# A change to a kernel

A Trainium2 kernel in raw Bass. Each change is traced through the code before it is run; then its result is given, and at the end why.

## The inputs

From the reference program:

~~~python
kernel_name = 'mk_dlrm_tower_d1_rec_r8_dc2d2c'
~~~

The reference program's inputs, by name, type and shape:

~~~text
r_dense: float32 [512, 128]
ids: int32 [512, 26]
tbl_0: float32 [1250, 128]
tbl_1: float32 [125000, 128]
tbl_2: float32 [1250, 128]
tbl_3: float32 [1250, 128]
tbl_4: float32 [1000, 128]
tbl_5: float32 [1250, 128]
tbl_6: float32 [1250, 128]
tbl_7: float32 [1000, 128]
tbl_8: float32 [1000, 128]
tbl_9: float32 [1250, 128]
tbl_10: float32 [1250, 128]
tbl_11: float32 [1000, 128]
tbl_12: float32 [1000, 128]
tbl_13: float32 [12500, 128]
tbl_14: float32 [1250, 128]
tbl_15: float32 [1000, 128]
tbl_16: float32 [1250, 128]
tbl_17: float32 [1250, 128]
tbl_18: float32 [1250, 128]
tbl_19: float32 [12500, 128]
tbl_20: float32 [1000, 128]
tbl_21: float32 [1000, 128]
tbl_22: float32 [1000, 128]
tbl_23: float32 [12500, 128]
tbl_24: float32 [1250, 128]
tbl_25: float32 [1000, 128]
W_top1: float32 [479, 512]
b_top1: float32 [512]
W_top2: float32 [512, 256]
b_top2: float32 [256]
W_top3: float32 [256, 1]
~~~

## The kernel

This version passes the check below.

~~~python
from contextlib import ExitStack
import concourse.bass as bass
from concourse import mybir
VOCABS = [1250, 125000, 1250, 1250, 1000, 1250, 1250, 1000, 1000, 1250, 1250, 1000, 1000, 12500, 1250, 1000,
          1250, 1250, 1250, 12500, 1000, 1000, 1000, 12500, 1250, 1000]
P = 128
B = 512
F = len(VOCABS)
HOT = [4, 7, 8, 11, 12, 15, 20, 21, 22, 25]
GATHERED = [f for f in range(F) if f not in HOT]
NH, NG = len(HOT), len(GATHERED)
V = F + 1
KH = 8
HP = P
KD = 6
RAW = 4
HALF = 64
TILE = 2 * HALF
TILES = B // TILE
LAST = TILES - 1
HALVES = B // HALF
CHUNKS = B * NG // P
GROUP = 4
GROUPS = CHUNKS // GROUP
QUAD = 32
PER = HALF // 4
RUN = 2
TWICE = range(10, 16)
EXTRA = len(TWICE)
SIZE = V + EXTRA
SLOTS = 5
EARLY = 3
QUAD_FIRST = (0, 5, 17, 22)
SMALL = ((2, 11), (3, 14))
MIDDLE = range(10, 18)
LATE = [first + slot for first in QUAD_FIRST for slot in range(EARLY, SLOTS)]
DENSE = 24
HOT_AT = [v for v in range(V) if v not in MIDDLE and v not in LATE and v != DENSE]
H1, H2 = 512, 256
N1, N2 = H1 // P, H2 // P
BANK = 512
SCALAR_GROUPS = (0, 1, 2, 3, 4, 6, 8, 13, 14)
WARM = (8, 10)
def emptied_by_scalar(groups):
    return sum(g in SCALAR_GROUPS for g in range(groups))
def program(nc, table, ids_and_base, dense_t, hot_table, hot_ids, w1_pairs, w1_dense, b1, w2, b2, w3, y):
    f32, f32r, i32, u32 = mybir.dt.float32, mybir.dt.float32r, mybir.dt.int32, mybir.dt.uint32
    ALU = mybir.AluOpType
    ACT = mybir.ActivationFunctionType
    with ExitStack() as ctx:
        def sb(name, shape, dt=f32):
            return ctx.enter_context(nc.sbuf_tensor(name, shape, dt))
        def ps(name, shape):
            return ctx.enter_context(nc.psum_tensor(name, shape, f32))
        def sem(name):
            return ctx.enter_context(nc.semaphore(name))
        ids_sb = sb("ids_sb", [P, 2, CHUNKS], i32)
        rows = sb("rows", [P, CHUNKS], i32)
        gathered = sb("gathered", [P, CHUNKS, P])
        ident = sb("ident", [P, P])
        pick = sb("pick", [P, NH], f32r)
        hot_sb = sb("hot_sb", [HP, RAW, KH, P])
        hot_high = sb("hot_high", [HP, 2, KH, P], f32r)
        hot_low = sb("hot_low", [HP, 2, KH, P], f32r)
        hot_ids_sb = sb("hot_ids_sb", [NH, B], i32)
        hot_ids_r = sb("hot_ids_r", [P, B], f32r)
        hot_rows = sb("hot_rows", [HP, KH])
        onehot = sb("onehot", [HP, 2, KH, B], f32r)
        distance = sb("distance", [HP, KH - KD, B])
        dense_sb = sb("dense_sb", [P, B])
        vecs = sb("vecs", [P, B // RUN, SIZE, RUN])
        pairs = sb("pairs", [P, TILES, SLOTS, TILE])
        w1p_sb = sb("w1p_sb", [P, SLOTS, H1])
        w1d_sb = sb("w1d_sb", [P, H1])
        b1_sb = sb("b1_sb", [P, N1])
        w2_sb = sb("w2_sb", [P, N1, H2])
        b2_sb = sb("b2_sb", [P, N2])
        w3_sb = sb("w3_sb", [P, N2])
        h1_sb = sb("h1_sb", [P, N1, TILE])
        h2_sb = sb("h2_sb", [P, 2, N2, TILE])
        y_sb = sb("y_sb", [1, B])
        found = ps("found", [P, 2, BANK])
        turned = ps("turned", [P, 2, BANK])
        early = ps("early", [P, 2, BANK])
        layers = ps("layers", [P, 2, BANK])
        def dots(half):
            bank = (early, found)[half % 4 // 2][:, half % 2, :]
            return bank.rearrange("p (g c) -> p g c", c=QUAD)
        late_dots = early[:, 0, 0:len(LATE) * PER].rearrange("p (q c g) -> p q c g", q=4, g=PER)
        h1_ps = [[layers[:, i // 2, i % 2 * TILE:(i % 2 + 1) * TILE] for i in range(N1)] for t in range(LAST)]
        h1_ps.append([early[:, 1, 0:TILE], layers[:, 0, 0:TILE], layers[:, 1, 0:TILE], layers[:, 0, TILE:2 * TILE]])
        h2_ps = [[layers[:, 1, (2 + o) * TILE:(3 + o) * TILE] for o in range(N2)] for t in range(LAST)]
        h2_ps.append([found[:, o, 0:TILE] for o in range(N2)])
        y_ps = [layers[0:1, 0, 2 * TILE:3 * TILE] for t in range(LAST)] + [turned[0:1, 1, 0:TILE]]
        whole = vecs[:, :, :, :]
        def vec_ap(sample, position, dims):
            start = whole.offset + (sample // RUN * SIZE + EXTRA + position) * RUN + sample % RUN
            return bass.AP(whole.tensor, start, [whole.ap[0]] + dims)
        def rows_of(sample):
            return vec_ap(sample, -EXTRA, [[RUN, QUAD]])
        def all_of(sample):
            return vec_ap(sample, 0, [[RUN, V]])
        def late_of(sample):
            return vec_ap(sample, LATE[0], [[17 * RUN, 2], [5 * RUN, 2], [RUN, 2]])
        def one_vector(position, first, n):
            return vecs[:, first // RUN:(first + n) // RUN, EXTRA + position, :]
        def middle_part(half, position, n):
            return vec_ap(half * HALF, position, [[SIZE * RUN, HALF // RUN], [RUN, n], [1, RUN]])
        def late_part(half, a):
            return vec_ap(half * HALF, LATE[4 * a], [[SIZE * RUN, HALF // RUN], [5 * RUN, 2], [RUN, 2], [1, RUN]])
        def turned_part(group, first, dims, bank=None):
            bank = turned[:, group % 2 if bank is None else bank, first * HALF:BANK]
            return bass.AP(bank.tensor, bank.offset, [bank.ap[0], [RUN, HALF // RUN]] + dims + [[1, RUN]])
        ids_in = sem("ids_in")
        dense_in = sem("dense_in")
        dense_out = sem("dense_out")
        hot_in = [sem(f"hot_in{f}") for f in range(NH)]
        hot_ids_in = sem("hot_ids_in")
        w1d_in = sem("w1d_in")
        w1_in = sem("w1_in")
        w2_in = sem("w2_in")
        small_in = sem("small_in")
        ident_zero = sem("ident_zero")
        ident_ready = sem("ident_ready")
        hot_rows_ready = sem("hot_rows_ready")
        hot_ids_zero = sem("hot_ids_zero")
        late_zero = sem("late_zero")
        rows_ready = sem("rows_ready")
        landed = [sem(f"landed{c}") for c in range(CHUNKS)]
        pick_ready = sem("pick_ready")
        ids_spread = sem("ids_spread")
        high_ready = sem("high_ready")
        low_ready = sem("low_ready")
        onehot_dve = sem("onehot_dve")
        distance_ready = sem("distance_ready")
        onehot_act = sem("onehot_act")
        found_ready = sem("found_ready")
        found_out = sem("found_out")
        rest_ready = sem("rest_ready")
        rest_out = sem("rest_out")
        turned_ready = sem("turned_ready")
        vecs_dve = sem("vecs_dve")
        vecs_act = sem("vecs_act")
        dots_ready = sem("dots_ready")
        late_ready = sem("late_ready")
        base_dve = sem("base_dve")
        base_act = sem("base_act")
        pairs_dve = sem("pairs_dve")
        pairs_act = sem("pairs_act")
        late_dve = sem("late_dve")
        late_act = sem("late_act")
        h1_first = sem("h1_first")
        h1_second = sem("h1_second")
        h1_last = sem("h1_last")
        h1_act = sem("h1_act")
        h1_dve = sem("h1_dve")
        h2_ready = sem("h2_ready")
        h2_act = sem("h2_act")
        h2_dve = sem("h2_dve")
        y_sum = sem("y_sum")
        y_out = sem("y_out")
        stored = sem("stored")
        def empty_turned(copy, group):
            half = group // 2
            if group % 2 == 0:
                copy(middle_part(half, -EXTRA, EXTRA), turned_part(group, 0, [[HALF, EXTRA]]))
                return copy(middle_part(half, MIDDLE[0], len(MIDDLE)), turned_part(group, 0, [[HALF, len(MIDDLE)]]))
            copy(late_part(half, 0), turned_part(group, 0, [[2 * HALF, 2], [HALF, 2]]))
            return copy(late_part(half, 1), turned_part(group, 4, [[2 * HALF, 2], [HALF, 2]]))
        def lift(engine, copy, half, quads, base_done, done):
            tile = half // 2
            src = dots(half)
            n = SLOTS if half < HALVES - 1 else EARLY
            def samples(j):
                at = half % 2 * HALF + j * PER
                return slice(at, at + PER)
            for q in (2, 3, 0, 1):
                for j in quads:
                    cols = src[QUAD * j:QUAD * (j + 1), :, QUAD_FIRST[q]:QUAD_FIRST[q] + n]
                    last = copy(pairs[QUAD * q:QUAD * (q + 1), tile, 0:n, samples(j)], cols.rearrange("p g t -> p t g"))
                if q == 3:
                    last.then_inc(base_done, 1)
            engine.wait_ge(base_done, half + 1)
            for q, first in SMALL:
                for j in quads:
                    cols = src[QUAD * j:QUAD * j + EXTRA, :, first:first + EARLY]
                    last = copy(pairs[QUAD * q:QUAD * q + EXTRA, tile, 0:EARLY, samples(j)],
                                cols.rearrange("p g t -> p t g"))
            last.then_inc(done, 1)
        def lift_late(copy, quads):
            for q in range(4):
                for j in quads:
                    dst = pairs[QUAD * q:QUAD * (q + 1), LAST, EARLY:SLOTS, HALF + j * PER:HALF + (j + 1) * PER]
                    last = copy(dst, late_dots[QUAD * j:QUAD * (j + 1), q, :, :])
            return last
        block = ctx.enter_context(nc.Block())
        @block.sync
        def _(sp):
            sp.dma_start(ids_sb[:, :, :], ids_and_base).then_inc(ids_in, 16)
            for f in range(NH):
                if f >= RAW:
                    sp.wait_ge(low_ready, f - RAW + 1)
                sp.dma_start(hot_sb[:, f % RAW, :, :], hot_table[:, f, :, :]).then_inc(hot_in[f], 16)
                if f == 0:
                    sp.dma_start(dense_sb[:, :], dense_t).then_inc(dense_in, 16)
                    sp.dma_start(w1d_sb[:, :], w1_dense).then_inc(w1d_in, 16)
            sp.dma_start(w1p_sb[:, :, :], w1_pairs).then_inc(w1_in, 16)
            sp.dma_start(b1_sb[:, :], b1).then_inc(small_in, 16)
            sp.dma_start(w2_sb[:, :, :], w2).then_inc(w2_in, 16)
            sp.dma_start(b2_sb[:, :], b2).then_inc(small_in, 16)
            sp.dma_start(w3_sb[:, :], w3).then_inc(small_in, 16)
            sp.wait_ge(y_out, TILES)
            sp.dma_start(y, y_sb[:, :]).then_inc(stored, 16)
            sp.wait_ge(stored, 16)
        @block.gpsimd
        def _(pool):
            nc.gpsimd.memset(ident[:, :], 0.0).then_inc(ident_zero, 1)
            pool.wait_ge(ident_zero, 1)
            nc.gpsimd.affine_select(out=ident[:, :], in_=ident[:, :], compare_op=ALU.not_equal, fill=1.0,
                                    base=0, pattern=[[-1, P]], channel_multiplier=1).then_inc(ident_ready, 1)
            nc.gpsimd.iota(hot_rows[:, :], [[1, KH]], base=0, channel_multiplier=KH,
                           allow_small_or_imprecise_dtypes=True).then_inc(hot_rows_ready, 1)
            pool.wait_ge(rows_ready, 1)
            for c in range(CHUNKS):
                nc.gpsimd.indirect_dma_start(
                    gathered[:, c, :], None, table,
                    bass.IndirectOffsetOnAxis(rows[:, c:c + 1].bitcast(u32), 0),
                ).then_inc(landed[c], 16)
        @block.tensor
        def _(pe):
            def spread_ids(f, bank):
                chosen = pick[:, f:f + 1].to_broadcast([P, HP])
                nc.tensor.matmul(bank, chosen, hot_ids_r[:, :], start=True, stop=True).then_inc(ids_spread, 1)
            def high_part(f, first, n):
                for k in range(KH):
                    parts = f + (1 if f == NH - 1 and first else 0)
                    if k in (0, KD // 2):
                        pe.wait_ge(onehot_dve, 2 * parts + (1 if k == 0 else 2))
                    if k == KD:
                        pe.wait_ge(onehot_act, parts + 1)
                    nc.tensor.matmul(found[:, f % 2, first:first + n], hot_high[:, f % 2, k, :],
                                     onehot[:, f % 2, k, first:first + n], start=k == 0, stop=False)
            def low_part(f, first, n):
                for k in range(KH):
                    last = nc.tensor.matmul(found[:, f % 2, first:first + n], hot_low[:, f % 2, k, :],
                                            onehot[:, f % 2, k, first:first + n], start=False, stop=k == KH - 1)
                return last
            def look_up(f, n):
                if f >= 2:
                    pe.wait_ge(found_out, f - 1)
                pe.wait_ge(high_ready, f + 1)
                high_part(f, 0, n)
                if f + 2 < NH:
                    spread_ids(f + 2, early[:, f % 2, :])
                pe.wait_ge(low_ready, f + 1)
                low_part(f, 0, n).then_inc(found_ready, 1)
            def rest(f):
                high_part(f, B // 2, B // 2)
                low_part(f, B // 2, B // 2).then_inc(rest_ready, 1)
            def emptied(groups):
                pe.wait_ge(vecs_act, emptied_by_scalar(groups))
                if groups > emptied_by_scalar(groups):
                    pe.wait_ge(vecs_dve, groups - emptied_by_scalar(groups))
            def turn(group):
                if group >= 2:
                    emptied(group - 1)
                for c in range(group * GROUP, (group + 1) * GROUP):
                    pe.wait_ge(landed[c], 16)
                    at = c % GROUP * P
                    last = nc.tensor.transpose(turned[:, group % 2, at:at + P], gathered[:, c, :], ident[:, :])
                last.then_inc(turned_ready, 1)
            def turn_last():
                emptied(GROUPS - 1)
                for c in range(CHUNKS - GROUP, CHUNKS):
                    pe.wait_ge(landed[c], 16)
                    at = c % 2 * P
                    bank = 1 if c < CHUNKS - 2 else 0
                    last = nc.tensor.transpose(turned[:, bank, at:at + P], gathered[:, c, :], ident[:, :])
                    if c == CHUNKS - 3:
                        last.then_inc(turned_ready, 1)
                last.then_inc(turned_ready, 1)
            def dot_products(half, first=0, n=PER):
                if first == 0:
                    emptied(2 * half + 2 if half < HALVES - 1 else 2 * half + 1)
                    if half >= 4:
                        pe.wait_ge(pairs_dve, half - 3)
                        pe.wait_ge(pairs_act, half - 3)
                bank = dots(half)
                for g in range(first, first + n):
                    for j in range(4):
                        s = half * HALF + j * PER + g
                        last = nc.tensor.matmul(bank[QUAD * j:QUAD * (j + 1), g, 0:V], rows_of(s), all_of(s),
                                                start=True, stop=True)
                if first + n == PER:
                    last.then_inc(dots_ready, 1)
            def late_dot_products(first, n):
                if first == 0:
                    pe.wait_ge(vecs_act, emptied_by_scalar(GROUPS) + 1)
                    pe.wait_ge(vecs_dve, GROUPS - emptied_by_scalar(GROUPS))
                for g in range(first, first + n):
                    for j in range(4):
                        s = (HALVES - 1) * HALF + j * PER + g
                        out = late_dots[QUAD * j:QUAD * (j + 1), :, :, g].rearrange("p q c -> p (q c)")
                        last = nc.tensor.matmul(out, rows_of(s), late_of(s), start=True, stop=True)
                if first + n == PER:
                    last.then_inc(late_ready, 1)
            def dense_part(t, i, start=True):
                nc.tensor.matmul(h1_ps[t][i], w1d_sb[:, i * P:(i + 1) * P], dense_sb[:, t * TILE:(t + 1) * TILE],
                                 start=start, stop=False, skip_group_check=True)
            def pairs_part(t, i, slots):
                for s in slots:
                    last = nc.tensor.matmul(h1_ps[t][i], w1p_sb[:, s, i * P:(i + 1) * P], pairs[:, t, s, :],
                                            start=False, stop=s == SLOTS - 1, skip_group_check=True)
                return last
            def lifted(halves):
                pe.wait_ge(pairs_dve, halves)
                pe.wait_ge(pairs_act, halves)
            def first_layer(t, i):
                if t:
                    if i < 2:
                        pe.wait_ge(h1_act, t)
                    else:
                        pe.wait_ge(h1_dve, t)
                        pe.wait_ge(h2_dve, t)
                    if t >= 2 and i < 2:
                        pe.wait_ge(y_out, t - 1)
                    dense_part(t, i)
                lifted(2 * t + 2)
                last = pairs_part(t, i, range(SLOTS))
                if i == 1:
                    last.then_inc(h1_first, 1)
                if i == 3:
                    last.then_inc(h1_second, 1)
            def second_part(t, o, i):
                return nc.tensor.matmul(h2_ps[t][o], w2_sb[:, i, o * P:(o + 1) * P], h1_sb[:, i, :],
                                        start=i == 0, stop=i == N1 - 1)
            def second_layer(t):
                pe.wait_ge(h1_act, t + 1)
                pe.wait_ge(h1_dve, t + 1)
                for o in range(N2):
                    for i in range(N1):
                        last = second_part(t, o, i)
                last.then_inc(h2_ready, 1)
            def third_layer(t):
                if 0 < t < LAST:
                    pe.wait_ge(y_out, t)
                if t < LAST:
                    pe.wait_ge(h1_act, min(t + 2, LAST))
                else:
                    pe.wait_ge(h2_act, 1)
                if t < LAST:
                    pe.wait_ge(h2_dve, t + 1)
                nc.tensor.matmul(y_ps[t], w3_sb[:, 0:1], h2_sb[:, t % 2, 0, :], start=True, stop=False)
                if t == LAST:
                    pe.wait_ge(h2_dve, t + 1)
                nc.tensor.matmul(y_ps[t], w3_sb[:, 1:2], h2_sb[:, t % 2, 1, :], start=False, stop=True).then_inc(y_sum, 1)
            def warm_up(n):
                for _ in range(n):
                    nc.tensor.transpose(turned[:, 0, 0:P], ident[:, :], ident[:, :])
            pe.wait_ge(ident_ready, 1)
            warm_up(WARM[0])
            pe.wait_ge(pick_ready, 1)
            spread_ids(0, early[:, 0, :])
            spread_ids(0, found[:, 1, :])
            spread_ids(1, early[:, 1, :])
            spread_ids(1, turned[:, 1, :])
            warm_up(WARM[1])
            for f in range(NH - 2):
                look_up(f, B)
                if f == 0:
                    pe.wait_ge(dense_in, 16)
                    pe.wait_ge(w1d_in, 16)
                if f < N1:
                    dense_part(0, f, start=f % 2 == 0)
                if f >= 2:
                    turn(f - 2)
            look_up(NH - 2, B // 2)
            turn(NH - 4)
            look_up(NH - 1, B // 2)
            pe.wait_ge(dense_out, 1)
            pe.wait_ge(found_out, NH)
            dot_products(0)
            rest(NH - 2)
            pe.wait_ge(onehot_dve, 2 * NH + 2)
            dot_products(1)
            rest(NH - 1)
            pe.wait_ge(rest_out, 1)
            dot_products(2, 0, PER // 2)
            turn(7)
            pe.wait_ge(w1_in, 16)
            first_layer(0, 2)
            dot_products(2, PER // 2, PER // 2)
            turn(8)
            first_layer(0, 3)
            turn(9)
            pe.wait_ge(rest_out, 2)
            dot_products(3, 0, PER // 2)
            first_layer(0, 0)
            first_layer(0, 1)
            dot_products(3, PER // 2, PER // 2)
            turn(10)
            pe.wait_ge(w2_in, 16)
            second_layer(0)
            dot_products(4, 0, PER // 2)
            turn(11)
            first_layer(1, 0)
            dot_products(4, PER // 2, PER // 2)
            first_layer(1, 1)
            turn(12)
            dot_products(5, 0, PER // 2)
            first_layer(1, 2)
            first_layer(1, 3)
            dot_products(5, PER // 2, PER // 2)
            turn(13)
            second_layer(1)
            dot_products(6, 0, PER // 2)
            pe.wait_ge(small_in, 48)
            third_layer(0)
            dot_products(6, PER // 2, PER // 2)
            first_layer(2, 2)
            turn(14)
            first_layer(2, 0)
            dense_part(LAST, 0)
            dot_products(7, 0, PER // 2)
            first_layer(2, 1)
            first_layer(2, 3)
            turn_last()
            dot_products(7, PER // 2, PER // 2)
            third_layer(1)
            second_layer(2)
            late_dot_products(0, PER // 2)
            lifted(2 * TILES)
            pairs_part(LAST, 0, range(EARLY))
            third_layer(2)
            dense_part(LAST, 2)
            late_dot_products(PER // 2, PER // 2)
            pe.wait_ge(y_out, LAST)
            dense_part(LAST, 1)
            dense_part(LAST, 3, start=False)
            pairs_part(LAST, 1, range(EARLY))
            pairs_part(LAST, 2, range(EARLY))
            pairs_part(LAST, 3, range(EARLY))
            pe.wait_ge(late_dve, 1)
            pe.wait_ge(late_act, 1)
            for i in (1, 3, 0, 2):
                pairs_part(LAST, i, range(EARLY, SLOTS)).then_inc(h1_last, 1)
            for i in (1, 0, 3, 2):
                if i % 2 == 0:
                    pe.wait_ge(h1_act, LAST + 1 + i // 2)
                else:
                    pe.wait_ge(h1_dve, LAST + 1 + i // 2)
                for o in range(N2):
                    second = nc.tensor.matmul(h2_ps[LAST][o], w2_sb[:, i, o * P:(o + 1) * P], h1_sb[:, i, :],
                                              start=i == 1, stop=i == 2)
            second.then_inc(h2_ready, 1)
            third_layer(LAST)
        @block.vector
        def _(dve):
            copy = nc.vector.tensor_copy
            def compare(f, first, n_samples):
                n = KD // 2
                for k in (0, n):
                    nc.vector.tensor_tensor(
                        onehot[:, f % 2, k:k + n, first:first + n_samples],
                        early[:, f % 2, first:first + n_samples].unsqueeze(1).to_broadcast([HP, n, n_samples]),
                        hot_rows[:, k:k + n].unsqueeze(2).to_broadcast([HP, n, n_samples]), ALU.is_equal,
                    ).then_inc(onehot_dve, 1)
            def one_hot(f, n_samples):
                if f >= 2:
                    dve.wait_ge(distance_ready, f + 1)
                    dve.wait_ge(found_ready, f - 1)
                else:
                    dve.wait_ge(ids_spread, 1 + 2 * f)
                compare(f, 0, n_samples)
                dve.wait_ge(high_ready, f + 1)
                nc.vector.tensor_tensor(hot_low[:, f % 2, :, :], hot_sb[:, f % RAW, :, :],
                                        hot_high[:, f % 2, :, :].bitcast(f32), ALU.subtract).then_inc(low_ready, 1)
            def keep_rest(f, n):
                dve.wait_ge(rest_ready, n)
                copy(one_vector(HOT_AT[f], B // 2, B // 2),
                     found[:, f % 2, B // 2:B].rearrange("p (n r) -> p n r", r=RUN)).then_inc(rest_out, 1)
            def vectors(group):
                dve.wait_ge(turned_ready, group + 1)
                empty_turned(copy, group).then_inc(vecs_dve, 1)
            def late_vectors():
                dve.wait_ge(turned_ready, GROUPS + 1)
                dve.wait_ge(dots_ready, HALVES)
                copy(late_part(HALVES - 1, 1), turned_part(GROUPS - 1, 0, [[2 * HALF, 2], [HALF, 2]], 0)).then_inc(vecs_dve, 1)
            def products(half):
                dve.wait_ge(dots_ready, half + 1)
                lift(dve, copy, half, (0, 1), base_dve, pairs_dve)
            def rectify(t, i):
                return nc.vector.tensor_scalar(h1_sb[:, i, :], h1_ps[t][i], b1_sb[:, i:i + 1], 0.0, ALU.add, ALU.max)
            def hidden(t):
                dve.wait_ge(h1_second, t + 1)
                rectify(t, 2)
                rectify(t, 3).then_inc(h1_dve, 1)
            def second_hidden(t, outputs):
                dve.wait_ge(h2_ready, t + 1)
                for o in outputs:
                    last = nc.vector.tensor_scalar(h2_sb[:, t % 2, o, :], h2_ps[t][o], b2_sb[:, o:o + 1], 0.0,
                                                   ALU.add, ALU.max)
                last.then_inc(h2_dve, 1)
            nc.vector.memset(hot_ids_r[:, :].bitcast(f32), 0.0).then_inc(hot_ids_zero, 1)
            for a in range(2):
                nc.vector.memset(late_part(HALVES - 1, a), 0.0).then_inc(late_zero, 1)
            dve.wait_ge(ids_in, 16)
            nc.vector.tensor_tensor(rows[:, :], ids_sb[:, 0, :], ids_sb[:, 1, :], ALU.add).then_inc(rows_ready, 1)
            dve.wait_ge(hot_rows_ready, 1)
            for f in range(NH):
                one_hot(f, B if f < NH - 1 else B // 2)
            dve.wait_ge(dense_in, 16)
            copy(one_vector(DENSE, 0, B), dense_sb[:, :].rearrange("p (n r) -> p n r", r=RUN)).then_inc(dense_out, 1)
            compare(NH - 1, B // 2, B // 2)
            vectors(5)
            products(0)
            keep_rest(NH - 2, 1)
            products(1)
            vectors(7)
            keep_rest(NH - 1, 2)
            products(2)
            vectors(9)
            dve.wait_ge(small_in, 48)
            hidden(0)
            products(3)
            vectors(10)
            vectors(11)
            second_hidden(0, range(N2))
            products(4)
            vectors(12)
            hidden(1)
            products(5)
            second_hidden(1, range(N2))
            products(6)
            hidden(2)
            late_vectors()
            products(7)
            second_hidden(2, range(N2))
            dve.wait_ge(late_ready, 1)
            lift_late(copy, (0, 1)).then_inc(late_dve, 1)
            for i in (1, 3):
                dve.wait_ge(h1_last, 2)
                rectify(LAST, i).then_inc(h1_dve, 1)
            second_hidden(LAST, (1,))
        @block.scalar
        def _(act):
            def copy(dst, src):
                return nc.scalar.activation(dst, src, ACT.Copy)
            def distances(f, bank):
                act.wait_ge(ids_spread, 2 + 2 * f if f < 2 else f + 3)
                if f:
                    act.wait_ge(onehot_act, f)
                for k in range(KD, KH):
                    last = nc.scalar.activation(distance[:, k - KD, :], bank, ACT.Abs,
                                                bias=hot_rows[:, k:k + 1], scale=-1.0)
                last.then_inc(distance_ready, 1)
            def one_hot(f, first=0, n=B):
                if f >= 2:
                    act.wait_ge(found_ready, f - 1)
                act.wait_ge(distance_ready, f + 1)
                nc.scalar.activation(onehot[:, f % 2, KD:KH, first:first + n], distance[:, :, first:first + n], ACT.Relu,
                                     bias=1.0, scale=-1.0).then_inc(onehot_act, 1)
            def high(f):
                act.wait_ge(hot_in[f], 16)
                if f >= 2:
                    act.wait_ge(found_ready, f - 1)
                copy(hot_high[:, f % 2, :, :], hot_sb[:, f % RAW, :, :]).then_inc(high_ready, 1)
            def keep_found(f, n):
                act.wait_ge(found_ready, f + 1)
                copy(one_vector(HOT_AT[f], 0, n),
                     found[:, f % 2, 0:n].rearrange("p (n r) -> p n r", r=RUN)).then_inc(found_out, 1)
            def vectors(group):
                act.wait_ge(turned_ready, group + 1)
                empty_turned(copy, group).then_inc(vecs_act, 1)
            def late_vectors():
                act.wait_ge(turned_ready, GROUPS)
                act.wait_ge(dots_ready, HALVES)
                copy(late_part(HALVES - 1, 0), turned_part(GROUPS - 1, 0, [[2 * HALF, 2], [HALF, 2]])).then_inc(vecs_act, 1)
            def products(half):
                act.wait_ge(dots_ready, half + 1)
                lift(act, copy, half, (2, 3), base_act, pairs_act)
            def rectify(t, i):
                return nc.scalar.activation(h1_sb[:, i, :], h1_ps[t][i], ACT.Relu, bias=b1_sb[:, i:i + 1])
            def hidden(t):
                act.wait_ge(h1_first, t + 1)
                rectify(t, 0)
                rectify(t, 1).then_inc(h1_act, 1)
            def result(t):
                act.wait_ge(y_sum, t + 1)
                copy(y_sb[0:1, t * TILE:(t + 1) * TILE], y_ps[t]).then_inc(y_out, 1)
            act.dma_start(hot_ids_sb[:, :], hot_ids).then_inc(hot_ids_in, 16)
            act.wait_ge(ident_ready, 1)
            copy(pick[:, :], ident[:, 0:NH])
            act.wait_ge(hot_ids_in, 16)
            act.wait_ge(hot_ids_zero, 1)
            copy(hot_ids_r[0:NH, :], hot_ids_sb[:, :]).then_inc(pick_ready, 1)
            act.wait_ge(hot_rows_ready, 1)
            distances(0, found[:, 1, :])
            high(0)
            one_hot(0)
            distances(1, turned[:, 1, :])
            for f in range(NH):
                if f + 1 < NH:
                    high(f + 1)
                    one_hot(f + 1, 0, B if f + 1 < NH - 1 else B // 2)
                if f >= 1:
                    keep_found(f - 1, B if f < NH - 1 else B // 2)
                if f >= 3 and f - 3 in SCALAR_GROUPS:
                    vectors(f - 3)
                if f + 2 < NH:
                    distances(f + 2, early[:, f % 2, :])
            keep_found(NH - 1, B // 2)
            one_hot(NH - 1, B // 2, B // 2)
            products(0)
            products(1)
            vectors(8)
            products(2)
            act.wait_ge(small_in, 48)
            hidden(0)
            products(3)
            products(4)
            hidden(1)
            vectors(13)
            products(5)
            result(0)
            vectors(14)
            products(6)
            hidden(2)
            late_vectors()
            products(7)
            result(1)
            result(2)
            act.wait_ge(late_ready, 1)
            lift_late(copy, (2, 3)).then_inc(late_act, 1)
            for i in (0, 2):
                act.wait_ge(h1_last, 3 + i // 2)
                rectify(LAST, i).then_inc(h1_act, 1)
            act.wait_ge(h2_ready, LAST + 1)
            nc.scalar.activation(h2_sb[:, LAST % 2, 0, :], h2_ps[LAST][0], ACT.Relu, bias=b2_sb[:, 0:1]).then_inc(h2_act, 1)
            result(LAST)
def kernel(**inputs):
    import numpy as np
    import concourse.bacc as bacc
    from concourse.bass_utils import run_bass_kernel_spmd
    x = {name: np.asarray(a) for name, a in inputs.items()}
    def chunked(a):
        by_half = a.reshape(HALVES, HALF, NG).transpose(0, 2, 1)
        return by_half.reshape(CHUNKS, P).T
    first = np.cumsum([0] + [VOCABS[f] for f in GATHERED[:-1]]).astype(np.int32)
    w1 = x["W_top1"]
    ref_number = [0] * V
    for fields, positions in ((HOT, HOT_AT), (GATHERED, list(MIDDLE) + LATE)):
        for f, v in zip(fields, positions):
            ref_number[v] = f + 1
    pair_row = {pair: r for r, pair in enumerate(zip(*np.triu_indices(V, k=1)))}
    row_vector = list(TWICE) + list(range(QUAD - EXTRA))
    w1_pairs = np.zeros((P, SLOTS, H1), w1.dtype)
    placed = set()
    for slot in reversed(range(SLOTS)):
        for quad, first_column in enumerate(QUAD_FIRST):
            small = dict(SMALL).get(quad) if slot < EARLY else None
            for row, n in enumerate(row_vector):
                m = first_column + slot if small is None or row >= EXTRA else small + slot
                pair = tuple(sorted((ref_number[n], ref_number[m])))
                if n != m and pair not in placed:
                    placed.add(pair)
                    w1_pairs[QUAD * quad + row, slot] = w1[pair_row[pair]]
    assert len(placed) == V * F // 2
    n_pairs = V * F // 2
    hot_table = np.zeros((HP * KH, NH, P), w1.dtype)
    for i, f in enumerate(HOT):
        hot_table[:VOCABS[f], i] = x[f"tbl_{f}"]
    arrays = {
        "table": np.concatenate([x[f"tbl_{f}"] for f in GATHERED]),
        "ids_and_base": np.ascontiguousarray(
            np.stack([chunked(x["ids"][:, GATHERED]), chunked(np.tile(first, (B, 1)))], axis=1)),
        "dense_t": np.ascontiguousarray(x["r_dense"].T),
        "hot_table": np.ascontiguousarray(hot_table.reshape(HP, KH, NH, P).transpose(0, 2, 1, 3)),
        "hot_ids": np.ascontiguousarray(x["ids"][:, HOT].T),
        "w1_pairs": w1_pairs,
        "w1_dense": np.ascontiguousarray(w1[n_pairs:]),
        "b1": np.ascontiguousarray(x["b_top1"].reshape(N1, P).T),
        "w2": np.ascontiguousarray(x["W_top2"].reshape(N1, P, H2).transpose(1, 0, 2)),
        "b2": np.ascontiguousarray(x["b_top2"].reshape(N2, P).T),
        "w3": np.ascontiguousarray(x["W_top3"].reshape(N2, P).T),
    }
    nc = bacc.Bacc("TRN2", target_bir_lowering=False, num_devices=1)
    aps = [nc.dram_tensor(name, a.shape, mybir.dt.from_np(a.dtype), kind="ExternalInput").ap()
           for name, a in arrays.items()]
    y = nc.dram_tensor("y", (1, B), mybir.dt.float32, kind="ExternalOutput").ap()
    program(nc, *aps, y)
    r = run_bass_kernel_spmd(nc, [arrays], core_ids=[0])
    return r.results[0]["y"].reshape(B, 1)
~~~

## The check

Each version is built for the chip and then run in the instruction-level simulator with its race detector on. The run must end, and the outputs must be finite and agree with the reference within bounds. A version can fail by a data race, a semaphore race, a deadlock, NaN or inf, wrong values, a read of memory that it has not written, or a refusal by the build. The simulator fills memory that was never written with NaN and refuses most reads of bytes that still belong to an earlier tile. The race detector takes semaphore waits and drains, with what follows from them, as order. Queue order serves between TensorE's matmuls and transposes, except in the row-tile case below; on another engine it does not order a compute instruction's write after an earlier compute instruction's read, whatever the distance. It also counts as data races, when nothing orders them, two engines on one PSUM bank and 32-partition quadrant, reads included; two matmuls from different row tiles of one tiling mode into one bank and quadrant; and two Pool instructions in which different Q7 cores both read or both write the same 16 partitions, the cores being counted from each operand's start partition. A wait on an engine's compute instruction covers its earlier compute instructions. Most reads of SBUF or PSUM bytes last written under another tensor's name are refused, padding included.

## Change 1, to the kernel above

~~~diff
--- before.py
+++ after.py
@@ -39,10 +39,10 @@
 H1, H2 = 512, 256
 N1, N2 = H1 // P, H2 // P
 BANK = 512
-SCALAR_GROUPS = (0, 1, 2, 3, 4, 6, 8, 13, 14)
+VECTOR_GROUPS = (8, 9, 12, 15)
 WARM = (8, 10)
 def emptied_by_scalar(groups):
-    return sum(g in SCALAR_GROUPS for g in range(groups))
+    return sum(g not in VECTOR_GROUPS for g in range(groups))
 def program(nc, table, ids_and_base, dense_t, hot_table, hot_ids, w1_pairs, w1_dense, b1, w2, b2, w3, y):
     f32, f32r, i32, u32 = mybir.dt.float32, mybir.dt.float32r, mybir.dt.int32, mybir.dt.uint32
     ALU = mybir.AluOpType
@@ -327,10 +327,7 @@
                     dense_part(t, i)
                 lifted(2 * t + 2)
                 last = pairs_part(t, i, range(SLOTS))
-                if i == 1:
-                    last.then_inc(h1_first, 1)
-                if i == 3:
-                    last.then_inc(h1_second, 1)
+                last.then_inc(h1_first if i < 2 else h1_second, 1)
             def second_part(t, o, i):
                 return nc.tensor.matmul(h2_ps[t][o], w2_sb[:, i, o * P:(o + 1) * P], h1_sb[:, i, :],
                                         start=i == 0, stop=i == N1 - 1)
@@ -381,70 +378,70 @@
             pe.wait_ge(found_out, NH)
             dot_products(0)
             rest(NH - 2)
+            turn(7)
             pe.wait_ge(onehot_dve, 2 * NH + 2)
             dot_products(1)
-            rest(NH - 1)
             pe.wait_ge(rest_out, 1)
             dot_products(2, 0, PER // 2)
-            turn(7)
+            rest(NH - 1)
+            dot_products(2, PER // 2, PER // 2)
             pe.wait_ge(w1_in, 16)
-            first_layer(0, 2)
-            dot_products(2, PER // 2, PER // 2)
-            turn(8)
+            first_layer(0, 0)
             first_layer(0, 3)
-            turn(9)
             pe.wait_ge(rest_out, 2)
             dot_products(3, 0, PER // 2)
-            first_layer(0, 0)
+            turn(8)
+            first_layer(0, 2)
+            turn(9)
+            dot_products(3, PER // 2, PER // 2)
             first_layer(0, 1)
-            dot_products(3, PER // 2, PER // 2)
-            turn(10)
+            dot_products(4, 0, PER // 2)
             pe.wait_ge(w2_in, 16)
             second_layer(0)
-            dot_products(4, 0, PER // 2)
+            dot_products(4, PER // 2, PER // 2)
+            first_layer(1, 0)
+            turn(10)
+            first_layer(1, 1)
             turn(11)
-            first_layer(1, 0)
-            dot_products(4, PER // 2, PER // 2)
-            first_layer(1, 1)
-            turn(12)
-            dot_products(5, 0, PER // 2)
             first_layer(1, 2)
             first_layer(1, 3)
-            dot_products(5, PER // 2, PER // 2)
-            turn(13)
-            second_layer(1)
-            dot_products(6, 0, PER // 2)
             pe.wait_ge(small_in, 48)
             third_layer(0)
+            dot_products(5)
+            turn(12)
+            second_layer(1)
+            first_layer(2, 0)
+            first_layer(2, 1)
+            turn(13)
+            first_layer(2, 3)
+            first_layer(2, 2)
+            dot_products(6, 0, PER // 2)
+            third_layer(1)
             dot_products(6, PER // 2, PER // 2)
-            first_layer(2, 2)
             turn(14)
-            first_layer(2, 0)
-            dense_part(LAST, 0)
-            dot_products(7, 0, PER // 2)
-            first_layer(2, 1)
-            first_layer(2, 3)
+            second_layer(2)
+            dot_products(7)
+            third_layer(2)
             turn_last()
-            dot_products(7, PER // 2, PER // 2)
-            third_layer(1)
-            second_layer(2)
-            late_dot_products(0, PER // 2)
-            lifted(2 * TILES)
-            pairs_part(LAST, 0, range(EARLY))
-            third_layer(2)
-            dense_part(LAST, 2)
-            late_dot_products(PER // 2, PER // 2)
             pe.wait_ge(y_out, LAST)
             dense_part(LAST, 1)
             dense_part(LAST, 3, start=False)
+            late_dot_products(0, PER // 2)
+            dense_part(LAST, 0)
+            dense_part(LAST, 2)
+            late_dot_products(PER // 2, PER // 2)
+            lifted(2 * TILES)
             pairs_part(LAST, 1, range(EARLY))
-            pairs_part(LAST, 2, range(EARLY))
             pairs_part(LAST, 3, range(EARLY))
+            pairs_part(LAST, 0, range(EARLY))
             pe.wait_ge(late_dve, 1)
             pe.wait_ge(late_act, 1)
+            pairs_part(LAST, 1, range(EARLY, SLOTS)).then_inc(h1_last, 1)
+            pairs_part(LAST, 3, range(EARLY, SLOTS)).then_inc(h1_last, 1)
+            pairs_part(LAST, 2, range(EARLY))
+            pairs_part(LAST, 0, range(EARLY, SLOTS)).then_inc(h1_last, 1)
+            pairs_part(LAST, 2, range(EARLY, SLOTS)).then_inc(h1_last, 1)
             for i in (1, 3, 0, 2):
-                pairs_part(LAST, i, range(EARLY, SLOTS)).then_inc(h1_last, 1)
-            for i in (1, 0, 3, 2):
                 if i % 2 == 0:
                     pe.wait_ge(h1_act, LAST + 1 + i // 2)
                 else:
@@ -492,7 +489,7 @@
             def rectify(t, i):
                 return nc.vector.tensor_scalar(h1_sb[:, i, :], h1_ps[t][i], b1_sb[:, i:i + 1], 0.0, ALU.add, ALU.max)
             def hidden(t):
-                dve.wait_ge(h1_second, t + 1)
+                dve.wait_ge(h1_second, 2 * t + 2)
                 rectify(t, 2)
                 rectify(t, 3).then_inc(h1_dve, 1)
             def second_hidden(t, outputs):
@@ -512,30 +509,27 @@
             dve.wait_ge(dense_in, 16)
             copy(one_vector(DENSE, 0, B), dense_sb[:, :].rearrange("p (n r) -> p n r", r=RUN)).then_inc(dense_out, 1)
             compare(NH - 1, B // 2, B // 2)
-            vectors(5)
             products(0)
             keep_rest(NH - 2, 1)
             products(1)
-            vectors(7)
             keep_rest(NH - 1, 2)
             products(2)
-            vectors(9)
+            vectors(8)
             dve.wait_ge(small_in, 48)
             hidden(0)
+            vectors(9)
             products(3)
-            vectors(10)
-            vectors(11)
+            products(4)
             second_hidden(0, range(N2))
-            products(4)
-            vectors(12)
             hidden(1)
             products(5)
+            vectors(12)
             second_hidden(1, range(N2))
+            hidden(2)
             products(6)
-            hidden(2)
+            second_hidden(2, range(N2))
             late_vectors()
             products(7)
-            second_hidden(2, range(N2))
             dve.wait_ge(late_ready, 1)
             lift_late(copy, (0, 1)).then_inc(late_dve, 1)
             for i in (1, 3):
@@ -582,7 +576,7 @@
             def rectify(t, i):
                 return nc.scalar.activation(h1_sb[:, i, :], h1_ps[t][i], ACT.Relu, bias=b1_sb[:, i:i + 1])
             def hidden(t):
-                act.wait_ge(h1_first, t + 1)
+                act.wait_ge(h1_first, 2 * t + 2)
                 rectify(t, 0)
                 rectify(t, 1).then_inc(h1_act, 1)
             def result(t):
@@ -605,31 +599,33 @@
                     one_hot(f + 1, 0, B if f + 1 < NH - 1 else B // 2)
                 if f >= 1:
                     keep_found(f - 1, B if f < NH - 1 else B // 2)
-                if f >= 3 and f - 3 in SCALAR_GROUPS:
+                if f >= 3 and f - 3 not in VECTOR_GROUPS:
                     vectors(f - 3)
                 if f + 2 < NH:
                     distances(f + 2, early[:, f % 2, :])
             keep_found(NH - 1, B // 2)
             one_hot(NH - 1, B // 2, B // 2)
             products(0)
+            vectors(7)
             products(1)
-            vectors(8)
             products(2)
             act.wait_ge(small_in, 48)
             hidden(0)
             products(3)
             products(4)
+            vectors(10)
             hidden(1)
+            vectors(11)
+            result(0)
+            products(5)
             vectors(13)
-            products(5)
-            result(0)
+            hidden(2)
             vectors(14)
+            result(1)
             products(6)
-            hidden(2)
+            result(2)
             late_vectors()
             products(7)
-            result(1)
-            result(2)
             act.wait_ge(late_ready, 1)
             lift_late(copy, (2, 3)).then_inc(late_act, 1)
             for i in (0, 2):
~~~

### Trace

1. Hunks in order.
   - `VECTOR_GROUPS = (8, 9, 12, 15)` replaces the scalar list, which changes the `emptied_by_scalar` counts.
   - `first_layer` increments `h1_first` or `h1_second` on every call.
   - The TensorE tail is reordered: turns, dot products, `rest`, layers, the last tile. The final `i` order is now (1, 3, 0, 2).
   - VectorE `hidden` waits for `2 * t + 2`. VectorE drops groups 5, 7, 10 and 11, gains 8, and moves `hidden(2)` and `second_hidden(2)`.
   - ScalarE `hidden` waits for `2 * t + 2`. ScalarE takes 0..7, 10, 11, 13 and 14, and `result` calls move.

2. Counts of emptied groups. ScalarE calls `vectors` for 0..6 in the loop (f = 3..9), then 7, 10, 11, 13, 14: 12 increments, and `late_vectors` makes 13. VectorE does 8, 9, 12 and late: 4. `late_dot_products` waits for 12 + 1 = 13 and 16 - 12 = 4. Both engines go through their groups in ascending order, so a prefix count names the right groups.

3. Does group 5 inside the ScalarE loop close a cycle? At f = 8 it runs `high(9)` (needs `found_ready` 8), `keep_found(7)`, then `vectors(5)`, which needs `turned_ready` 6. TensorE issues `turn(5)` right after `look_up(7)`, with `emptied(4)`. At f = 9, `vectors(6)` needs `turn(6)`, issued before `look_up(9)`. No cycle.

4. Start of the tail. `dot_products(0)` goes to early bank 0, `rest(8)` to found bank 0 after `found_out` 10. `turn(7)` needs `vecs_act` 6 and writes turned bank 1, last read by group 5. `dot_products(1)` waits for `onehot_dve` 22, so both compares of early bank 1 are over. `dot_products(2, 0, ...)` follows `rest_out` 1, which frees found bank 0. `rest(9)` writes found bank 1 while half 2 fills bank 0; its waits are `onehot_dve` 21 and 22 and `onehot_act` 11, and ScalarE's second `one_hot(9)` is number 11. `keep_rest(9)` makes `rest_out` 2 before half 3 enters found bank 1.

5. Tile 0. `first_layer(0, 0)` and `(0, 3)` need two pairs increments per side; ScalarE's second comes after `vectors(7)`, whose turn is issued. The calls have no start flag, yet the bits in layers banks 0 and 1 come from the early `dense_part`, and nothing between starts a group there. `h1_second` reaches 2 after calls 3 and 2; `h1_first` after 0 and 1. Was the old single increment on i = 3 or i = 1 relied on anywhere else? Only the two `hidden` functions wait on these, and both now ask for 2, 4, 6: both matmul groups of the bank are complete whatever their order.

6. Middle waits. VectorE: `products(2)`, `vectors(8)` (turn 8 issued), `hidden(0)`, `vectors(9)`, `products(3)`. TensorE's `turn(8)` needs act 7 and `turn(9)` act 8. `dot_products(4)` needs act 8 and dve 2, met before `products(3)`. `second_layer(0)` needs `h1_act` 1 and `h1_dve` 1. `turn(10)` needs dve 1, `turn(11)` dve 2. `first_layer(1, 2)` needs `h2_dve` 1, reached after `products(4)`, whose matmuls are already issued.

7. `third_layer(0)` now comes before `dot_products(5)`: it waits for `h1_act` 2, so ScalarE has left layers bank 0. ScalarE's `hidden(1)` needs `h1_first` 4, already issued, then `vectors(11)`, `result(0)`. `dot_products(5)` needs act 10 and dve 2. `turn(12)` needs act 9; `second_layer(1)` needs both tile 1 rectifications. `first_layer(2, 0)` has `y_out` 1, and `lifted(6)` comes from `products(5)` on both engines, with its dots issued.

8. Tile 2. `turn(13)` needs act 10 and dve 2. `first_layer(2, 3)` needs `h2_dve` 2; VectorE reaches it through `vectors(12)`, whose turn is issued. Its start clears only bits of finished groups in bank 1, and `(2, 2)` starts after `(2, 3)` has ended. The PSUM page of the Trainium skill says `first_mm` clears bits and not data, so the finished sums stay readable. `dot_products(6)` needs act 11 (group 13), dve 3. `third_layer(1)` needs `h1_act` 3, and `h1_first` 6 is issued. `turn(14)` waits for dve 3, so group 12 has left turned bank 0.

9. `second_layer(2)`, then half 7: act 12, dve 3, pairs 4. The late columns it reads hold the VectorE memset, covered by VectorE's later increments. `third_layer(2)` needs `y_out` 2 and `h2_dve` 3. VectorE has `second_hidden(2)` before `late_vectors`, and ScalarE has `result(1)` before `products(6)`, so both come.

10. Late dots overwrite early bank 0, holding half 4. The pairs waits of `dot_products(7)` ask only for 4, that is halves 0..3. Is half 4 still being read? The waits for `vecs_act` 13 and `vecs_dve` 4 follow `late_vectors`, which stands after `products(4)` and `products(6)` on each engine. The same covers half 5 in early bank 1 before `dense_part(LAST, 0)`. Vecs late parts are rewritten only after `dots_ready` 8.

11. Last tile flags. `dense_part(LAST, 1)` starts layers bank 0 after `y_out` 3; number 3 then overwrites on cleared bits, and no later start touches that bank. Numbers 0 and 2 start early bank 1 and layers bank 1, the latter free by `h2_dve` 3. Half 7's pairs are covered by `lifted(8)`, and late slots by `late_dve` and `late_act`.

12. `h1_last` is 1 and 2 after i = 1 and 3, so VectorE reads layers bank 0 while TensorE writes layers bank 1 and early bank 1 only. ScalarE waits for 3 (i = 0 whole) and 4 (i = 2 whole). The closing loop waits dve 4, dve 5, act 4, act 5, starts at i = 1 and stops at i = 2, matching its order. Found banks are free by `lifted(8)`; turned bank 1 by `vecs_act` 13.

13. Reuse of `h1_sb` and `h2_sb`: each `hidden(t)` waits on a TensorE matmul issued after `second_layer(t - 1)`, and `second_hidden(2)` on `h2_ready` 3, after `third_layer(0)`. Tile 3's writes follow `third_layer(1)` likewise.

14. No open fault remains. The riskiest access is the late dots over half 4 in early bank 0, closed by the waits for `vecs_act` 13 and `vecs_dve` 4 with `products(6)` ahead of `late_vectors`. The forecast is a pass.

Verdict before the run: it passes the check (chance of passing: 91 in 100).

### Result

The version passed the check. It also gave the right result on a Trainium2 chip.

## Why change 1 passed

A near version deadlocked:

~~~text
DeadlockException: Deadlock detected!
simulate(): machine quiescent with 28 timeline(s) still parked — deadlock:
  core 0 I-1418: parked on SemWait { wait: SyncWait { sync_type: semaphore, id: 201, ant_name: Some("vecs_act"), wait_mode: sem_ge_imm, wait_value: Some(14), wait_reg: None }, receive_overhead_ns: 12 }
  core 0 I-1743: parked on SemWait { wait: SyncWait { sync_type: semaphore, id: 203, ant_name: Some("late_ready"), wait_mode: sem_ge_imm, wait_value: Some(1), wait_reg: None }, receive_overhead_ns: 7 }
[cut]
~~~

From that version to this one:

~~~diff
--- before.py
+++ after.py
@@ -40,5 +40,5 @@
 N1, N2 = H1 // P, H2 // P
 BANK = 512
-VECTOR_GROUPS = (8, 9, 12)
+VECTOR_GROUPS = (8, 9, 12, 15)
 WARM = (8, 10)
 def emptied_by_scalar(groups):
~~~

The easiest place to break is the count behind the late slots. Group 15 is split: each engine's `late_vectors()` copies one half and increments once. `late_dot_products` waits for `emptied_by_scalar(GROUPS) + 1` on `vecs_act` and `GROUPS - emptied_by_scalar(GROUPS)` on `vecs_dve`. That fits only if group 15 is counted for VectorE, with the `+ 1` standing for ScalarE's half.

`VECTOR_GROUPS = (8, 9, 12, 15)` gives 12, so the waits are 13 and 4. ScalarE makes 7 increments in its loop (groups 0 to 6), 5 more for 7, 10, 11, 13 and 14, and 1 late: 13. VectorE makes 3 for 8, 9 and 12, and 1 late: 4. Both are met exactly.

The near version left 15 out. The helper then returned 13, and the wait became `vecs_act` 14, one above the 13 increments made. Its message shows I-1418 parked on exactly that, likely TensorE in `late_dot_products`. `late_ready` was then never raised, so I-1743 stayed parked on 1. The rule comes from the code and the message: a semaphore wait above the total that its increments add never ends. The earlier kernel's `SCALAR_GROUPS` did not contain 15, so its counts already fitted.

The trace in hindsight. The forecast was right. Step 2 decided it: it recounted 13 `vecs_act` and 4 `vecs_dve` increments against waits of 13 and 4, which is where the near version broke.

Step 12 is false in "writes layers bank 1 and early bank 1 only". After `h1_dve` 4 the closing loop's i = 1 matmuls write both `found` banks, possibly while `rectify(LAST, 3)` still reads layers bank 0. The banks are different, so no conflict follows.

The pass, in the simulator and on the chip, agrees with the reuse of early bank 0 and with the reordered last tile. No step rested on left-out lines.

To carry over. When a list of one engine's groups is replaced by its complement, recount the increments each engine makes against each wait derived from the list, above all for a group that both engines share.
